# Rescheduling the attention and weight-quantisation phases of a fused adaLN block across the five engines, with one modulation product moved earlier

A Trainium2 kernel in raw Bass, reviewed for correctness before it was run.

## The reference

~~~python
import numpy as np
import jax
import jax.numpy as jnp
def _softmax(x, axis=-1):
    return jax.nn.softmax(x, axis=axis)
def _gelu(x):
    return jax.nn.gelu(x, approximate=True)
def _silu(x):
    return jax.nn.silu(x)
def _sigmoid(x):
    return jax.nn.sigmoid(x)
def _layernorm(x, axis=-1, eps=1e-05):
    m = jnp.mean(x, axis=axis, keepdims=True)
    v = jnp.var(x, axis=axis, keepdims=True)
    return (x - m) / jnp.sqrt(v + eps)
def _scatter_add(tgt, idx, src, axis=0):
    return tgt.at[idx].add(src)
def _segment_sum(src, seg, n):
    return jax.ops.segment_sum(src, seg, n)
kernel_name = 'mk_adaln_d1_jaxref_r8_479349'
def setup_inputs(seed: int=0):
    np.random.seed(seed)
    _w = jnp.asarray
    def _L0_attn_setup():
        import jax, jax.numpy as jnp
        import numpy as np
        B, S, H = (4, 256, 256)
        key = jax.random.key(seed)
        k1, k2, k3 = jax.random.split(key, 3)
        xav_qkv = float(np.sqrt(6.0 / (H + 3 * H)))
        xav_out = float(np.sqrt(6.0 / (H + H)))
        return {'hidden_states': jax.random.normal(k1, (B, S, H), dtype=jnp.float32), 'w_qkv': jax.random.uniform(k2, (3 * H, H), minval=-xav_qkv, maxval=xav_qkv, dtype=jnp.float32), 'b_qkv': jnp.zeros((3 * H,), dtype=jnp.float32), 'w_out': jax.random.uniform(k3, (H, H), minval=-xav_out, maxval=xav_out, dtype=jnp.float32), 'b_out': jnp.zeros((H,), dtype=jnp.float32)}
    _L0_attn_in = _L0_attn_setup()
    def _L0_ffn_setup():
        import jax, jax.numpy as jnp
        import numpy as np
        GROUP_SIZE = 64
        def ternary_quant(w_fp32, g=GROUP_SIZE):
            w = w_fp32.astype(jnp.bfloat16)
            w_g = w.reshape(-1, g)
            scale = jnp.clip(jnp.mean(jnp.abs(w_g), axis=-1, keepdims=True), 1e-08, None)
            q = jnp.clip(jnp.round(w_g / scale), -1, 1)
            w_hat = (q * scale).reshape(w.shape)
            return w + jax.lax.stop_gradient(w_hat - w)
        def rms_norm(x):
            eps = jnp.finfo(x.dtype).eps.astype(jnp.float32)
            xf = x.astype(jnp.float32)
            inv = jax.lax.rsqrt(jnp.mean(xf * xf, axis=-1, keepdims=True) + eps)
            return (xf * inv).astype(x.dtype)
        key = jax.random.key(seed)
        k1, k2, k3 = jax.random.split(key, 3)
        B, S, D = (2, 256, 256)
        H = 4 * D
        x = jax.random.normal(k1, (B, S, D), dtype=jnp.float32).astype(jnp.bfloat16)
        w_gate_up = jax.random.normal(k2, (2 * H, D), dtype=jnp.float32) * 0.02
        w_proj = jax.random.normal(k3, (D, H), dtype=jnp.float32) * 0.02
        return {'x': x, 'w_gate_up': w_gate_up, 'w_proj': w_proj}
    _L0_ffn_in = _L0_ffn_setup()
    _L0_c = _w((lambda *s: np.random.randn(*s).astype(np.float32) * 0.05)(2, 256))
    _L0_wmod = _w((lambda *s: np.random.randn(*s).astype(np.float32) * 0.05)(256, 6 * 256) * 256 ** (-0.5))
    _d = {'L0_attn_hidden_states': _L0_attn_in['hidden_states'], 'L0_attn_w_qkv': _L0_attn_in['w_qkv'], 'L0_attn_b_qkv': _L0_attn_in['b_qkv'], 'L0_attn_w_out': _L0_attn_in['w_out'], 'L0_attn_b_out': _L0_attn_in['b_out'], 'L0_ffn_w_gate_up': _L0_ffn_in['w_gate_up'], 'L0_ffn_w_proj': _L0_ffn_in['w_proj'], 'L0_c': _L0_c, 'L0_wmod': _L0_wmod}
    _x0 = _d['L0_attn_hidden_states']
    _d['L0_attn_hidden_states'] = jax.random.normal(jax.random.fold_in(jax.random.key(seed), 1), (2, 512, 256), dtype=_x0.dtype)
    del _x0
    return _d
def reference(L0_attn_hidden_states, L0_attn_w_qkv, L0_attn_b_qkv, L0_attn_w_out, L0_attn_b_out, L0_ffn_w_gate_up, L0_ffn_w_proj, L0_c, L0_wmod):
    def _L0_attn_ref(hidden_states, w_qkv, b_qkv, w_out, b_out):
        import jax, jax.numpy as jnp
        import numpy as np
        B, S, H = (4, 256, 256)
        Bc, Sc, Hc = hidden_states.shape
        scaling = jnp.sqrt(jnp.asarray(Hc, hidden_states.dtype))
        qkv = jnp.einsum('bsh,oh->bso', hidden_states, w_qkv) + b_qkv
        q, k, v = jnp.split(qkv, 3, axis=-1)
        scores = jnp.einsum('bqh,bkh->bqk', q, k) / scaling
        probs = jax.nn.softmax(scores, axis=-1)
        context = jnp.einsum('bqk,bkh->bqh', probs, v)
        out = jnp.einsum('bsh,oh->bso', context, w_out) + b_out
        return out
    def _L0_ffn_ref(x, w_gate_up, w_proj):
        import jax, jax.numpy as jnp
        import numpy as np
        GROUP_SIZE = 64
        def ternary_quant(w_fp32, g=GROUP_SIZE):
            w = w_fp32.astype(jnp.bfloat16)
            w_g = w.reshape(-1, g)
            scale = jnp.clip(jnp.mean(jnp.abs(w_g), axis=-1, keepdims=True), 1e-08, None)
            q = jnp.clip(jnp.round(w_g / scale), -1, 1)
            w_hat = (q * scale).reshape(w.shape)
            return w + jax.lax.stop_gradient(w_hat - w)
        def rms_norm(x):
            eps = jnp.finfo(x.dtype).eps.astype(jnp.float32)
            xf = x.astype(jnp.float32)
            inv = jax.lax.rsqrt(jnp.mean(xf * xf, axis=-1, keepdims=True) + eps)
            return (xf * inv).astype(x.dtype)
        wq_gu = ternary_quant(w_gate_up)
        gu = jnp.einsum('bsd,hd->bsh', x, wq_gu)
        gate, up = jnp.split(gu, 2, axis=-1)
        h = jax.nn.silu(gate) * up
        hn = rms_norm(h)
        wq_p = ternary_quant(w_proj)
        return jnp.einsum('bsh,dh->bsd', hn, wq_p)
    x = L0_attn_hidden_states
    mod = (_silu(L0_c) @ L0_wmod).reshape(L0_c.shape[0], 6, 1, -1)
    sa, ca, ga, sb, cb, gb = (mod[:, 0], mod[:, 1], mod[:, 2], mod[:, 3], mod[:, 4], mod[:, 5])
    ga = (2 * (ga >= 0) - 1) * jnp.maximum(jnp.abs(ga), 0.25)
    gb = (2 * (gb >= 0) - 1) * jnp.maximum(jnp.abs(gb), 0.25)
    h = _layernorm(x, axis=-1) * (1 + ca) + sa
    x = x + ga * _L0_attn_ref(h, L0_attn_w_qkv, L0_attn_b_qkv, L0_attn_w_out, L0_attn_b_out)
    h = _layernorm(x, axis=-1) * (1 + cb) + sb
    x = x + gb * _L0_ffn_ref(h, L0_ffn_w_gate_up, L0_ffn_w_proj)
    return x
_drawn_inputs = setup_inputs
def setup_inputs(seed=0):
    import zlib
    import numpy as np
    out = dict(_drawn_inputs(seed))
    spreads = {'L0_attn_b_qkv': (0.0, 0.333), 'L0_attn_b_out': (0.0, 0.338)}
    factors = {}
    for name, (base, spread) in spreads.items():
        noise = np.random.default_rng([zlib.crc32(name.encode()), seed]).standard_normal(out[name].shape)
        drawn = base * np.exp(spread * noise) if base else spread * noise
        out[name] = jnp.asarray(drawn.astype(out[name].dtype))
    for name, factor in factors.items():
        out[name] = (out[name] * factor).astype(out[name].dtype)
    return out
~~~

## The kernel before

This version passed the check below.

Parts that the change does not touch are left out, as marked.

~~~python
import concourse.bass as bass
from concourse import mybir
from contextlib import ExitStack
F32 = mybir.dt.float32
F32R = mybir.dt.float32r
BF16 = mybir.dt.bfloat16
FP16 = mybir.dt.float16
ALU = mybir.AluOpType
ACT = mybir.ActivationFunctionType
AX = mybir.AxisListType
P = 128
B, S, D = 2, 512, 256
HID = 4 * D
TB = S // P
NT = B * TB
DC = D // P
HT = HID // P
GROUP = 64
CH = 1024
NG = CH // GROUP
GU_CHUNKS = 2 * HID * D // (P * CH)
PR_CHUNKS = D * HID // (P * CH)
NCH = GU_CHUNKS + PR_CHUNKS
CT = HT // PR_CHUNKS
STAGE = 4
WARM = 5
SCALE = 1.0 / 16.0
LN_EPS = 1e-5
RMS_EPS = 2.0 ** -23
MIN_SCALE = 1.0011717677116394e-08
MAGIC = 1.5 * 2.0 ** 23
SPLIT = 1.0 + 2.0 ** -9
SA, CA, GA, SB, CB, GB = range(6)
RATIO_STEPS = 6
QORDER = [0, 2, 1, 3, 4, 5]
BLOCKS = [(0, 0), (1, 0), (0, 1), (1, 1)]
HIDDEN = [(c, b, t) for c, b in BLOCKS for t in range(CT)]
W_T_AFTER = [2, 3, 4, 6]
W_T_AFTER_HIDDEN = [4, 13]
MS0_AFTER = 9
_ORDER = [
    ("cols", 6), ("A", 0), ("vecs", 1), ("modA", 6), ("woT", 7), ("zT", 0, 0, 4), ("zT", 0, 1, 5),
    ("modG", 6), ("T", 0, 0, 2), ("T", 0, 1, 3), ("M", 0), ("cbo", 6), ("gaB", 4), ("V", 0, 6), ("V", 1, 7),
    ("S", 0, 0), ("S", 1, 1), ("V", 2, 6), ("V", 3, 7), ("zT", 1, 0, 4), ("zT", 1, 1, 5),
    ("T", 1, 0, 2), ("T", 1, 1, 3), ("gcbB", 4), ("V", 4, 6), ("V", 5, 7), ("V", 6, 6), ("V", 7, 7),
]
for _n in range(NT):
    _ORDER.append(("PT", _n, 2 + _n % 2))
    if _n + 2 < NT:
        _ORDER.append(("S", _n + 2, _n % 2))
    _ORDER.append(("PV", _n, 6 + _n % 2))
    if _n == 1:
        _ORDER += [("modB", 4), ("gbB", 5)]
    if _n == 5:
        _ORDER += [("z2T", 0, 0, 4), ("z2T", 0, 1, 5)]
    if _n in W_T_AFTER:
        _ORDER.append(("wT", QORDER[W_T_AFTER.index(_n)], 4 + _n % 2))
for _u in range(len(HIDDEN)):
    _ORDER += [("gate", _u, _u % 2), ("up", _u, 2 + _u % 2)]
    if _u == 2:
        _ORDER += [("z2T", 1, 0, 4), ("z2T", 1, 1, 5)]
    if _u in W_T_AFTER_HIDDEN:
        _ORDER.append(("wT", QORDER[len(W_T_AFTER) + W_T_AFTER_HIDDEN.index(_u)], 4 + _u % 2))
    if _u == MS0_AFTER:
        _ORDER.append(("ms", 0, 4))
for _n in range(NT):
    _ORDER.append(("Y", _n, 6 + _n % 2))
    if _n == 1:
        _ORDER.append(("ms", 1, 5))
USES, BEFORE, _last = {}, {}, {}
for _u in _ORDER:
    _bank, _use = _u[-1], _u[:-1]
    USES[_use] = (_bank, sum(1 for _b, _ in USES.values() if _b == _bank))
    if _bank in _last:
        BEFORE[_use] = _last[_bank]
    _last[_bank] = _use
def build(nc, x_d, wqkv_d, bqkv_d, wout_d, bout_d, wgu_d, wpr_d, c_d, wmod_d, out_d):
    ctx = ExitStack()
    with ctx:
        attention = ExitStack()
        def sb(name, shape, dt=F32, scope=ctx):
            return scope.enter_context(nc.sbuf_tensor(name, shape, dt))
        def sem(name):
            return ctx.enter_context(nc.semaphore(name))
# ... lines 85 to 88 left out
        ones = sb("ones", [P, P])
        rows = sb("rows", [6, D])
        cols = sb("cols_sb", [P, 2, DC, 6])
        ec = sb("ec", [P, 2, B])
        e1 = sb("e1", [P, 2, B])
        rc = sb("rc", [P, 2, B])
        sc = sb("sc", [P, 2, B])
        modc = sb("modc", [P, 6, DC, B])
        gabs = sb("gabs", [P, DC, B])
        gsgn = sb("gsgn", [P, DC, B])
        cbo = sb("cbo", [P, DC])
        gcb = sb("gcb", [P, DC, B])
        diag = sb("diag", [P, 4, P])
# ... lines 102 to 141 left out
        A = sb("A_sb", [P, DC, D], scope=attention)
        M = sb("M_sb", [P, DC, D + 2], scope=attention)
        hT = sb("hT", [P, DC, B, S], scope=attention)
        TT = sb("TT", [P, DC, B, S], scope=attention)
        V = sb("V_sb", [P, NT, D], scope=attention)
# ... lines 147 to 156 left out
        bank = [ctx.enter_context(nc.psum_tensor(f"bank{k}", [P, 512], F32)) for k in range(8)]
# ... lines 158 to 199 left out
        s_cast = sem("s_cast")
        s_ratio = sem("s_ratio")
        s_what = sem("s_what")
        s_tern = sem("s_tern")
# ... lines 204 to 212 left out
        s_out = sem("s_out")
        def written(eng, *use):
            k, n = USES[use]
            eng.wait_ge(bank_written[k], n + 1)
            return bank[k]
        def reader_done(name, *at):
            if name in ("S", "PT", "PV", "V", "gate", "up", "Y", "ms"):
                return {"S": s_prob, "PT": s_probT, "PV": s_res, "V": s_V, "gate": s_sg, "up": s_g,
                        "Y": s_y, "ms": s_msq}[name], at[0] + 1
            if name in ("zT", "T", "z2T"):
                return {"zT": s_hT, "T": s_T, "z2T": s_h2}[name], DC * at[0] + at[1] + 1
            if name == "wT":
                return s_wT, QORDER.index(at[0]) + 1
            return {"cols": (s_cols, 1), "modA": (s_mod, 1), "modG": (s_mod, 2), "modB": (s_mod, 3), "A": (s_A, 1),
                    "woT": (s_woT, 1), "vecs": (s_vecs, 1), "M": (s_M, 1), "cbo": (s_cbo, 1),
                    "gaB": (s_B, 1), "gcbB": (s_B, 2), "gbB": (s_B, 3)}[name]
        def added(u):
            return sum(1 for c, b, t in HIDDEN[:u + 1] if c * CT + t)
        block = ctx.enter_context(nc.Block())
        @block.sync
        def _(sp):
            x_v = x_d.rearrange("b (p i) d -> b p (i d)", p=P)
            wmod_v = wmod_d.rearrange("(p k) n -> p k n", p=P)
            wqkv_v = wqkv_d.rearrange("(m p j) d -> p m (j d)", m=3, p=P)
            wqkv_s = wqkv[:, :, :, :].rearrange("p m j d -> p m (j d)")
            def load_x(b):
                for half in range(2):
                    i = TB // 2 * half
                    sp.dma_start(x[:, b * TB + i:b * TB + i + 2, :].rearrange("p i d -> p (i d)"),
                                 x_v[b, :, i * D:(i + 2) * D]).then_inc(d_x[2 * b + half], 16)
            sp.dma_start(wqkv_s[:, 0:2, :], wqkv_v[:, 0:2, :]).then_inc(d_wqk, 16)
            load_x(0)
            sp.dma_start(wmod[:, :, 0:2 * D], wmod_v[:, :, 0:2 * D]).then_inc(d_modA, 16)
            sp.dma_start(wout[:, :, :], wout_d.rearrange("(o p) d -> p o d", p=P)).then_inc(d_wout, 16)
            sp.dma_start(wmod[:, :, 2 * D:3 * D], wmod_v[:, :, 2 * D:3 * D]).then_inc(d_modG, 16)
            sp.dma_start(wqkv_s[:, 2, :], wqkv_v[:, 2, :]).then_inc(d_wv, 16)
            load_x(1)
            gu_v = wgu_d.rearrange("(c p t) d -> c p (t d)", p=P, t=CT)
            pr_v = wpr_d.rearrange("(o p) h -> o p h", p=P)
            for k, c in enumerate(QORDER):
                if k == 2:
                    sp.dma_start(wmod[:, :, 3 * D:6 * D], wmod_v[:, :, 3 * D:6 * D]).then_inc(d_modB, 16)
                if k >= STAGE:
                    sp.wait_ge(s_cast, k - STAGE + 1)
                src = gu_v[c] if c < GU_CHUNKS else pr_v[c - GU_CHUNKS]
                sp.dma_start(raw[:, k % STAGE, :], src).then_inc(d_w[k], 16)
            out_v = out_d.rearrange("b (p i) d -> b p (i d)", p=P)
            for n in range(0, NT, 2):
                sp.wait_ge(s_out, n + 2)
                b, i = n // TB, n % TB
                sp.dma_start(out_v[b, :, i * D:(i + 2) * D],
                             x[:, n:n + 2, :].rearrange("p i d -> p (i d)")).then_inc(d_out, 16)
            sp.wait_ge(d_out, 16 * NT // 2)
        @block.gpsimd
        def _(pool):
# ... lines 268 to 273 left out
            pool.wait_ge(s_pool, 2)
            pool.tensor_scalar(identb[:, :], ident[:, :], 1.0, None, ALU.mult).then_inc(s_const, 1)
            chain = [2]
            def link(ins):
                chain[0] += 1
                ins.then_inc(s_pool, 1)
                pool.wait_ge(s_pool, chain[0])
            pool.wait_ge(s_const, 3)
            def rstd_of(b):
                t = slice(b * TB, b * TB + TB)
                pool.wait_ge(s_mv, b + 1)
                link(pool.tensor_scalar(ve[:, t], mv[:, t, 1], LN_EPS, None, ALU.add))
                pool.tensor_tensor(rstd[:, t], ve[:, t], nhalf[:, t], ALU.pow).then_inc(s_rstd, 1)
            def add_bias(n):
                pool.wait_ge(s_B, 2)
                pool.wait_ge(s_z, n + 1)
                pool.tensor_tensor(x[:, n, :], x[:, n, :], gcbB[:, n // TB, :], ALU.add).then_inc(s_xb, 1)
            def rstd2_of(n):
                pool.wait_ge(s_mv2, n + 1)
                link(pool.tensor_scalar(ve2[:, n:n + 1], mv2[:, n, 1:2], LN_EPS, None, ALU.add))
                pool.tensor_tensor(rstd2[:, n:n + 1], ve2[:, n:n + 1], nhalf[:, n:n + 1],
                                   ALU.pow).then_inc(s_rstd2, 1)
            def rms_of(b):
                t = slice(b * TB, b * TB + TB)
                pool.wait_ge(s_msq, b + 1)
                pool.tensor_tensor(rms[:, t], msq[:, t], nhalf[:, t], ALU.pow).then_inc(s_rms, 1)
            def straight_through(k, step):
                w, t = wq[:, QORDER[k], :], what[:, k % 2, :]
                if step == 0:
                    pool.wait_ge(s_what, k + 1)
                    pool.tensor_tensor(t, t, w, ALU.subtract).then_inc(s_tern, 1)
                else:
                    pool.wait_ge(s_tern, 2 * k + 1)
                    pool.tensor_tensor(w, w, t, ALU.add).then_inc(s_tern, 1)
            rstd_of(0)
            rstd_of(1)
            add_bias(0)
            straight_through(0, 0)
            straight_through(0, 1)
            add_bias(1)
            straight_through(1, 0)
            straight_through(1, 1)
            for n in range(NT):
                if n + 2 < NT:
                    add_bias(n + 2)
                rstd2_of(n)
                k = 2 + n // 2
                if n < 6 and n % 2:
                    straight_through(k, 0)
                    straight_through(k, 1)
            for u, (c, b, t) in enumerate(HIDDEN):
                if u in (5, 9):
                    straight_through(5, u // 9)
                if c * CT + t == 0:
                    continue
                pool.wait_ge(s_sq, u + 1)
                ins = pool.tensor_tensor(acc[:, b, :], acc[:, b, :], sq[:, u % 2, :], ALU.add)
                ins.then_inc(s_acc, 1)
                pool.wait_ge(s_acc, added(u))
                if u == MS0_AFTER + 1:
                    rms_of(0)
            rms_of(1)
        @block.scalar
        def _(act):
            act.dma_start(rows[0:2, :], c_d).then_inc(d_rows, 16)
            act.dma_start(rows[2:5, :], bqkv_d.rearrange("(r d) -> r d", r=3)).then_inc(d_rows, 16)
            act.dma_start(rows[5:6, :], bout_d.rearrange("(r d) -> r d", r=1)).then_inc(d_rows, 16)
            act.wait_ge(s_cols, 1)
            act.activation(ec[:, :, :], cols[:, 0, :, 0:2], ACT.Exp, scale=-1.0).then_inc(s_ec, 1)
            def h_chunk(b, dc):
                ps = written(act, "zT", b, dc)
                if b == 0 and dc == 0:
                    act.wait_ge(s_modA, 1)
                ins = act.activation(hT[:, dc, b, :], ps[:, :], ACT.Identity, bias=modc[:, SA, dc, b:b + 1],
                                     scale=modc[:, CA, dc, b:b + 1])
                ins.then_inc(s_hT, 1)
            def t_chunk(b, dc):
                ps = written(act, "T", b, dc)
                if b == 0 and dc == 0:
                    act.wait_ge(s_vecs, 1)
                ins = act.activation(TT[:, dc, b, :], ps[:, :], ACT.Identity, bias=uk[:, dc:dc + 1])
                ins.then_inc(s_T, 1)
            def spread(name, dst):
                ps = written(act, name)
                ins = act.activation(dst[:, :, :].rearrange("p b d -> p (b d)"), ps[:, :], ACT.Copy)
                ins.then_inc(s_B, 1)
            def exponentials(n):
                ps = written(act, "S", n)
                act.wait_ge(s_nb, n + 1)
                if n >= 2:
                    written(act, "PT", n - 2)
                ins = act.activation(prob[:, n % 2, :], ps[:, :], ACT.Exp, bias=nbias[:, n:n + 1],
                                     scale=SCALE, accum_out=rsum[:, n:n + 1])
                ins.then_inc(s_prob, 1)
            def prob_t(n):
                ps = written(act, "PT", n)
                if n >= 2:
                    written(act, "PV", n - 2)
                ins = act.activation(probT[:, n % 2, :, :].rearrange("p k q -> p (k q)"), ps[:, :], ACT.Copy)
                ins.then_inc(s_probT, 1)
            def cast(k):
                act.wait_ge(d_w[k], 16)
                act.activation(wq[:, QORDER[k], :], raw[:, k % STAGE, :], ACT.Copy).then_inc(s_cast, 1)
            def h2_chunk(b, dc):
                ps = written(act, "z2T", b, dc)
                if b == 0 and dc == 0:
                    act.wait_ge(s_modB, 1)
                if b == 1:
                    act.wait_ge(s_lo, dc + 1)
                ins = act.activation(h2[:, dc, :], ps[:, :], ACT.Identity, bias=modc[:, SB, dc, b:b + 1],
                                     scale=modc[:, CB, dc, b:b + 1])
                ins.then_inc(s_h2, 1)
                act.wait_ge(s_h2, DC * b + dc + 1)
                act.activation(h2hi[:, dc, b, :], h2[:, dc, :], ACT.Copy).then_inc(s_hi, 1)
            def w_t(c):
                ps = written(act, "wT", c)[:, :].bitcast(BF16)
                if c < GU_CHUNKS:
                    dst = wguT[:, c, :, :, :].rearrange("p d t h -> p (d t h)")
                    ins = act.activation(dst, ps, ACT.Copy)
                else:
                    oc = c - GU_CHUNKS
                    ins = act.activation(wprT[:, :, oc * P:(oc + 1) * P],
                                         ps.rearrange("p (h o) -> p h o", h=HT), ACT.Copy)
                ins.then_inc(s_wT, 1)
            ps = written(act, "woT")
            act.activation(woT[:, :, :].rearrange("p j o -> p (j o)"), ps[:, :], ACT.Copy).then_inc(s_woT, 1)
            h_chunk(0, 0)
            h_chunk(0, 1)
            t_chunk(0, 0)
            t_chunk(0, 1)
            ps = written(act, "M")
            act.activation(M[:, :, 0:D], ps[:, :].rearrange("p (c o) -> p c o", c=DC), ACT.Copy).then_inc(s_M, 1)
            spread("gaB", gaB)
            cast(0)
            cast(1)
            h_chunk(1, 0)
            h_chunk(1, 1)
            exponentials(0)
            t_chunk(1, 0)
            t_chunk(1, 1)
            spread("gcbB", gcbB)
            exponentials(1)
            cast(2)
            for n in range(NT):
                prob_t(n)
                if n + 2 < NT:
                    exponentials(n + 2)
                if n < NCH - 3:
                    cast(n + 3)
                if n == 2:
                    spread("gbB", gbB)
                if n - 1 in W_T_AFTER:
                    w_t(QORDER[W_T_AFTER.index(n - 1)])
                if n == 6:
                    h2_chunk(0, 0)
                    h2_chunk(0, 1)
            def silu(u):
                ps = written(act, "gate", u)
                if u >= 2:
                    act.wait_ge(s_g, u - 1)
                ins = act.activation(sg[:, u % 2, :], ps[:, :], ACT.Silu)
                ins.then_inc(s_sg, 1)
            def halves(u):
                c, b, t = HIDDEN[u]
                act.wait_ge(s_g, u + 1)
                act.activation(ghi[:, b, c * CT + t, :], g32[:, u % 2, :], ACT.Copy).then_inc(s_ghi, 1)
                if c * CT + t == 0:
                    dst = acc[:, b, :]
# ... lines 442 to 447 left out
            for u in range(1, len(HIDDEN) + 1):
                if u - 2 in W_T_AFTER_HIDDEN:
                    w_t(QORDER[len(W_T_AFTER) + W_T_AFTER_HIDDEN.index(u - 2)])
                if u < len(HIDDEN):
                    silu(u)
# ... lines 453 to 457 left out
        def _(dve):
            chain = [0]
            def link(ins):
                chain[0] += 1
                ins.then_inc(s_dve, 1)
                dve.wait_ge(s_dve, chain[0])
            def stats_of(b):
                for i in range(TB):
                    n = b * TB + i
# ... lines 467 to 470 left out
                for n in range(b * TB, b * TB + TB):
                    last = dve.bn_aggr(mv[:, n, :], stats[:, n, :])
                last.then_inc(s_mv, 1)
            def normalise(b):
                dve.wait_ge(s_rstd, b + 1)
                for n in range(b * TB, b * TB + TB):
                    dve.tensor_scalar(z[:, n, :], x[:, n, :], mv[:, n, 0:1], rstd[:, n:n + 1],
                                      ALU.subtract, ALU.mult).then_inc(s_z, 1)
            def gate(j):
                link(dve.scalar_tensor_tensor(gabs[:, :, :], modc[:, j, :, :], -1.0, modc[:, j, :, :],
                                              ALU.mult, ALU.max))
                link(dve.tensor_scalar(gabs[:, :, :], gabs[:, :, :], 0.25, None, ALU.max))
                link(dve.tensor_scalar(gsgn[:, :, :], modc[:, j, :, :], 0.0, 2.0, ALU.is_ge, ALU.mult))
                link(dve.scalar_tensor_tensor(modc[:, j, :, :], gsgn[:, :, :], -1.0, gabs[:, :, :],
                                              ALU.add, ALU.mult))
            def diagonals(dst, src):
                for b in range(B):
                    for oc in range(DC):
                        last = dve.tensor_scalar(dst[:, b * DC + oc, :], ident[:, :], src[:, oc, b:b + 1],
                                                 None, ALU.mult)
                last.then_inc(s_diag, 1)
            def values(n):
                ps = written(dve, "V", n)
                if n == 0:
                    dve.wait_ge(s_B, 1)
                dve.tensor_scalar(cqs[:, n:n + 1], ps[:, D:D + 1], bqbk[:, 0:1], SCALE, ALU.add, ALU.mult)
                ins = dve.tensor_tensor(V[:, n, :], ps[:, 0:D], gaB[:, n // TB, :], ALU.mult)
                ins.then_inc(s_V, 1)
            def maximum(n):
                ps = written(dve, "S", n)
                link(dve.reduce_max(rowmax[:, n:n + 1], ps[:, :], AX.X))
                link(dve.tensor_scalar(smax[:, n:n + 1], rowmax[:, n:n + 1], SCALE, cqs[:, n:n + 1],
                                       ALU.mult, ALU.add))
                dve.tensor_scalar(nbias[:, n:n + 1], smax[:, n:n + 1], -1.0, cqs[:, n:n + 1],
                                  ALU.mult, ALU.add).then_inc(s_nb, 1)
            def residual(n):
                dve.wait_ge(s_prob, n + 1)
                link(dve.reciprocal(rinv[:, n:n + 1], rsum[:, n:n + 1]))
                ps = written(dve, "PV", n)
                dve.wait_ge(s_xb, n + 1)
                ins = dve.scalar_tensor_tensor(x[:, n, :], ps[:, 0:D], rinv[:, n:n + 1], x[:, n, :],
                                               ALU.mult, ALU.add)
                ins.then_inc(s_res, 1)
                dve.wait_ge(s_res, n + 1)
                link(dve.bn_stats(stats2[:, n, :], x[:, n, :]))
                dve.bn_aggr(mv2[:, n, :], stats2[:, n, :]).then_inc(s_mv2, 1)
            def normalise2(n):
                dve.wait_ge(s_rstd2, n + 1)
                dve.tensor_scalar(z[:, n, :], x[:, n, :], mv2[:, n, 0:1], rstd2[:, n:n + 1],
                                  ALU.subtract, ALU.mult).then_inc(s_z2, 1)
            def each_of(v, c):
                return v[:, c, :].unsqueeze(2).to_broadcast([P, NG, GROUP])
            def groups(v):
                return v.rearrange("p (g n) -> p g n", n=GROUP)
            def ratio(k):
                c = QORDER[k]
                w = wq[:, c, :]
                done_steps = RATIO_STEPS * k
                dve.wait_ge(s_cast, k + 1)
                dve.tensor_reduce(gsum[:, c, :], groups(w), AX.X, ALU.add, apply_absolute_value=True)\
                   .then_inc(s_ratio, 1)
                dve.wait_ge(s_ratio, done_steps + 1)
                dve.tensor_scalar(gscale[:, c, :], gsum[:, c, :], 1.0 / GROUP, MIN_SCALE, ALU.mult, ALU.max)\
                   .then_inc(s_ratio, 1)
                dve.wait_ge(s_ratio, done_steps + 2)
                dve.reciprocal(ginv[:, c, :], gscale[:, c, :]).then_inc(s_ratio, 1)
                dve.wait_ge(s_ratio, done_steps + 3)
                if k >= 2:
                    dve.wait_ge(s_what, k - 1)
                dve.scalar_tensor_tensor(groups(quant[:, k % 2, :]), groups(w), 1.0 / SPLIT, each_of(ginv, c),
                                         ALU.mult, ALU.mult).then_inc(s_ratio, 1)
                q = quant[:, k % 2, :]
                dve.wait_ge(s_ratio, done_steps + 4)
                dve.tensor_scalar(q, q, MAGIC, MAGIC, ALU.add, ALU.subtract).then_inc(s_ratio, 1)
                dve.wait_ge(s_ratio, done_steps + 5)
                dve.tensor_scalar(q, q, 1.0, -1.0, ALU.min, ALU.max).then_inc(s_ratio, 1)
            def scaled(k):
                dve.wait_ge(s_ratio, RATIO_STEPS * (k + 1))
                if k >= 2:
                    dve.wait_ge(s_tern, 2 * (k - 1))
                dve.tensor_tensor(groups(what[:, k % 2, :]), groups(quant[:, k % 2, :]),
                                  each_of(gscale, QORDER[k]), ALU.mult).then_inc(s_what, 1)
            def modulation(part, first, last, ready=None):
                ps = written(dve, ("modA", "modG", "modB")[part])
                ins = dve.tensor_copy(modc[:, first:last, :, :].rearrange("p j c b -> p (j c b)"),
                                      ps[:, 0:(last - first) * DC * B])
                ins.then_inc(s_mod, 1)
                dve.wait_ge(s_mod, part + 1)
                if ready is not None:
                    slot = first + 1
                    dve.tensor_scalar(modc[:, slot, :, :], modc[:, slot, :, :], 1.0, None, ALU.add)\
                       .then_inc(ready, 1)
            def lower(b):
                for dc in range(DC):
                    dve.wait_ge(s_hi, DC * b + dc + 1)
                    dve.tensor_tensor(h2lo[:, dc, b, :], h2[:, dc, :], h2hi[:, dc, b, :].bitcast(F32),
                                      ALU.subtract).then_inc(s_lo, 1)
            ps = written(dve, "cols")
            ins = dve.tensor_copy(cols[:, :, :, :].rearrange("p a k r -> p (a k r)"), ps[:, 0:24])
            ins.then_inc(s_cols, 1)
            dve.wait_ge(s_ec, 1)
            link(dve.tensor_scalar(e1[:, :, :], ec[:, :, :], 1.0, None, ALU.add))
            link(dve.reciprocal(rc[:, :, :], e1[:, :, :]))
            dve.tensor_tensor(sc[:, :, :], cols[:, 0, :, 0:2], rc[:, :, :], ALU.mult).then_inc(s_sc, 1)
            dve.tensor_copy(bqr[:, :, :], cols[:, 0, :, 2:3].to_broadcast([P, 2, P])).then_inc(s_bqr, 1)
            ps = written(dve, "A")
            dve.tensor_copy(A[:, :, :].rearrange("p c e -> p (c e)"), ps[:, :]).then_inc(s_A, 1)
            stats_of(0)
            ps = written(dve, "vecs")
            dve.tensor_copy(uk[:, :], ps[:, 0:2])
            dve.tensor_copy(M[:, :, D:D + 1].rearrange("p c o -> p (c o)"), ps[:, 2:4])
            dve.tensor_copy(bqbk[:, :], ps[:, 4:5]).then_inc(s_vecs, 1)
            modulation(0, SA, CA + 1, s_modA)
            normalise(0)
            modulation(1, GA, GA + 1)
            gate(GA)
            diagonals(diag, modc[:, GA, :, :])
            stats_of(1)
            normalise(1)
            ps = written(dve, "cbo")
            dve.tensor_tensor(cbo[:, :], ps[:, 0:DC], cols[:, 1, :, 5], ALU.add).then_inc(s_cbo, 1)
            dve.wait_ge(s_cbo, 1)
            for oc in range(DC):
                last = dve.tensor_scalar(gcb[:, oc, :], modc[:, GA, oc, :], cbo[:, oc:oc + 1], None, ALU.mult)
            link(last)
            diagonals(diag2, gcb[:, :, :])
            values(0)
            values(1)
            maximum(0)
            maximum(1)
            values(2)
            values(3)
            ratio(0)
            scaled(0)
            for n in range(TB, NT):
                values(n)
                if n == TB:
                    ratio(1)
            for n in range(NT):
                if n + 2 < NT:
                    maximum(n + 2)
                if n == 0:
                    scaled(1)
                if n == 1:
                    modulation(2, SB, GB + 1, s_modB)
                    gate(GB)
                    dve.wait_ge(s_B, 1)
                    diagonals(diag, modc[:, GB, :, :])
                residual(n)
                if n >= 1:
                    normalise2(n - 1)
                k = 2 + n // 2
                if k < NCH and n % 2 == 0:
                    ratio(k)
                elif k < NCH:
                    scaled(k)
                if n == 6:
                    lower(0)
            normalise2(NT - 1)
            def product(u):
                ps = written(dve, "up", u)
                dve.wait_ge(s_sg, u + 1)
                if u >= 2:
                    dve.wait_ge(s_ghi, u - 1)
                    dve.wait_ge(s_sq, u - 1)
                    dve.wait_ge(s_glo, u - 1)
                ins = dve.tensor_tensor(g32[:, u % 2, :], ps[:, :], sg[:, u % 2, :], ALU.mult)
                ins.then_inc(s_g, 1)
            def rest(u):
                c, b, t = HIDDEN[u]
                dve.wait_ge(s_ghi, u + 1)
                dve.tensor_tensor(glo[:, b, c * CT + t, :], g32[:, u % 2, :],
                                  ghi[:, b, c * CT + t, :].bitcast(F32), ALU.subtract).then_inc(s_glo, 1)
            def mean_squares(b):
                ps = written(dve, "ms", b)
                dve.tensor_scalar(msq[:, b * TB:b * TB + TB], ps[:, 0:TB], 1.0 / HID, RMS_EPS,
                                  ALU.mult, ALU.add).then_inc(s_msq, 1)
            product(0)
            for u in range(1, len(HIDDEN) + 1):
# ... lines 650 to 656 left out
            for n in range(NT):
                b = n // TB
                ps = written(dve, "Y", n)
                if n % TB == 0:
                    dve.wait_ge(s_rms, b + 1)
                dve.scalar_tensor_tensor(y[:, n % 2, :], ps[:, 0:D], rms[:, n:n + 1], gbB[:, b, :],
                                         ALU.mult, ALU.mult).then_inc(s_y, 1)
                if n == 1:
                    mean_squares(1)
                dve.wait_ge(s_y, n + 1)
                dve.tensor_tensor(x[:, n, :], x[:, n, :], y[:, n % 2, :], ALU.add).then_inc(s_out, 1)
        @block.tensor
        def _(pe):
# ... lines 670 to 676 left out
            def z_t(name, b, dc, ready):
# ... lines 678 to 682 left out
                done(ins, name, b, dc)
            def modulation(name, first, last):
                ps = take(name)
                for s in range((last - first) * DC):
# ... lines 687 to 691 left out
            def q_keys(b, ec_):
# ... lines 693 to 697 left out
                done(ins, "T", b, ec_)
            def values(n):
                b, i = n // TB, n % TB
                ps = take("V", n)
# ... lines 702 to 734 left out
            def w_t(c):
                ps = take("wT", c)[:, :].bitcast(BF16)
                pe.wait_ge(s_tern, 2 * (QORDER.index(c) + 1))
                for j in range(CH // P):
                    if c < GU_CHUNKS:
# ... lines 740 to 749 left out
            pe.wait_ge(s_const, 3)
            pe.wait_ge(d_rows, 48)
            ps = take("cols")
            for a in range(2):
# ... lines 754 to 776 left out
            pe.wait_ge(d_modA, 16)
            modulation("modA", SA, CA + 1)
            ps = take("woT")
            pe.wait_ge(d_wout, 16)
            for j in range(2):
                for oc in range(DC):
                    ins = pe.transpose(ps[:, j * D + oc * P:j * D + (oc + 1) * P], wout[:, oc, j:D:2],
                                       ident[:, :])
            done(ins, "woT")
            z_t("zT", 0, 0, s_z)
            z_t("zT", 0, 1, s_z)
            pe.wait_ge(d_modG, 16)
            modulation("modG", GA, GA + 1)
            pe.wait_ge(s_A, 1)
            pe.wait_ge(s_hT, DC)
            q_keys(0, 0)
# ... lines 793 to 800 left out
            done(ins, "M")
            ps = take("cbo")
            for oc in range(DC):
                for j in range(2):
                    ins = pe.matmul(ps[:, oc:oc + 1], woT[:, j, oc * P:(oc + 1) * P], cols[:, 0, j, 4:5],
                                    start=(j == 0), stop=(j == 1))
            done(ins, "cbo")
            spread("gaB", diag, 1)
            pe.wait_ge(s_M, 1)
            pe.wait_ge(s_vecs, 1)
            values(0)
            values(1)
            scores(0)
            scores(1)
            values(2)
            values(3)
            z_t("zT", 1, 0, s_z)
            z_t("zT", 1, 1, s_z)
            q_keys(1, 0)
            q_keys(1, 1)
            spread("gcbB", diag2, 2)
            for n in range(TB, NT):
                values(n)
            for n in range(NT):
                prob_t(n)
                if n + 2 < NT:
                    scores(n + 2)
                context(n)
                if n == 1:
                    pe.wait_ge(d_modB, 16)
                    modulation("modB", SB, GB + 1)
                    spread("gbB", diag, 3)
                if n == 5:
                    z_t("z2T", 0, 0, s_z2)
                    z_t("z2T", 0, 1, s_z2)
                if n in W_T_AFTER:
                    w_t(QORDER[W_T_AFTER.index(n)])
            def hidden(name, u, c, b, t):
                ps = take(name, u)
                for dc in range(DC):
                    for h, half in enumerate((h2hi, h2lo)):
                        ins = pe.matmul(ps[:, :], wguT[:, c, dc, t, :], half[:, dc, b, :],
                                        start=(dc == 0 and h == 0), stop=(dc == DC - 1 and h == 1))
                done(ins, name, u)
            last_of = [max(u for u, h in enumerate(HIDDEN) if h[1] == b) for b in range(B)]
            def squares(b):
                ps = take("ms", b)
                pe.wait_ge(s_acc, added(last_of[b]))
                for i in range(TB):
                    ins = pe.matmul(ps[:, i:i + 1], acc[:, b, i * P:(i + 1) * P], ones[:, 0:1],
                                    start=True, stop=True)
                done(ins, "ms", b)
            for u, (c, b, t) in enumerate(HIDDEN):
                if t == 0:
                    if b == 0:
                        pe.wait_ge(s_wT, 2 * c + 2)
                    if c == 0:
                        pe.wait_ge(s_lo, DC * (b + 1))
                hidden("gate", u, c, b, t)
                hidden("up", u, c + PR_CHUNKS, b, t)
                if u == 2:
                    z_t("z2T", 1, 0, s_z2)
                    z_t("z2T", 1, 1, s_z2)
                if u in W_T_AFTER_HIDDEN:
                    w_t(QORDER[len(W_T_AFTER) + W_T_AFTER_HIDDEN.index(u)])
                if u == MS0_AFTER:
                    squares(0)
            pe.wait_ge(s_wT, NCH)
            for n in range(NT):
                b, i = n // TB, n % TB
# ... lines 871 to 873 left out
                for ht in range(HT):
                    for h, half in enumerate((ghi, glo)):
                        ins = pe.matmul(ps[:, 0:D], half[:, b, ht, i * P:(i + 1) * P], wprT[:, ht, :],
                                        start=(ht == 0 and h == 0), stop=(ht == HT - 1 and h == 1))
                done(ins, "Y", n)
                if n == 1:
                    squares(1)
_INS = ["L0_attn_hidden_states", "L0_attn_w_qkv", "L0_attn_b_qkv", "L0_attn_w_out", "L0_attn_b_out",
        "L0_ffn_w_gate_up", "L0_ffn_w_proj", "L0_c", "L0_wmod"]
_OUT = ((B, S, D), "float32")
def kernel(**inputs):
# ... lines 885 to 890 left out
    for name in _INS:
        a = _np.ascontiguousarray(inputs[name])
        arrays[f"in_{name}"] = a
        args.append(nc.dram_tensor(f"in_{name}", a.shape, _mybir.dt.from_np(a.dtype), kind="ExternalInput").ap())
    out = nc.dram_tensor("out", _OUT[0], _mybir.dt.from_np(_np.dtype(_OUT[1])), kind="ExternalOutput").ap()
# ... lines 896 to 899 left out
~~~

## The change

The change shortens the critical path without altering the arithmetic. The small `rows` loads move to the SP queue, the PSUM copy of `A` moves from the vector to the scalar engine, and weight casts start earlier. The ternary quantisation step is split into `means` and `rounded` so the vector engine can interleave it with the attention work. The modulation product `modB` is computed before the attention loop in bank 5, so its gate and diagonals are ready when `gbB` is spread, and two more warm-up matmuls are issued.

~~~diff
--- before.py
+++ after.py
@@ -22,9 +22,9 @@
 PR_CHUNKS = D * HID // (P * CH)
 NCH = GU_CHUNKS + PR_CHUNKS
 CT = HT // PR_CHUNKS
 STAGE = 4
-WARM = 5
+WARM = 7
 SCALE = 1.0 / 16.0
 LN_EPS = 1e-5
 RMS_EPS = 2.0 ** -23
 MIN_SCALE = 1.0011717677116394e-08
@@ -42,16 +42,17 @@
     ("cols", 6), ("A", 0), ("vecs", 1), ("modA", 6), ("woT", 7), ("zT", 0, 0, 4), ("zT", 0, 1, 5),
     ("modG", 6), ("T", 0, 0, 2), ("T", 0, 1, 3), ("M", 0), ("cbo", 6), ("gaB", 4), ("V", 0, 6), ("V", 1, 7),
     ("S", 0, 0), ("S", 1, 1), ("V", 2, 6), ("V", 3, 7), ("zT", 1, 0, 4), ("zT", 1, 1, 5),
     ("T", 1, 0, 2), ("T", 1, 1, 3), ("gcbB", 4), ("V", 4, 6), ("V", 5, 7), ("V", 6, 6), ("V", 7, 7),
+    ("modB", 5),
 ]
 for _n in range(NT):
     _ORDER.append(("PT", _n, 2 + _n % 2))
     if _n + 2 < NT:
         _ORDER.append(("S", _n + 2, _n % 2))
     _ORDER.append(("PV", _n, 6 + _n % 2))
     if _n == 1:
-        _ORDER += [("modB", 4), ("gbB", 5)]
+        _ORDER.append(("gbB", 5))
     if _n == 5:
         _ORDER += [("z2T", 0, 0, 4), ("z2T", 0, 1, 5)]
     if _n in W_T_AFTER:
         _ORDER.append(("wT", QORDER[W_T_AFTER.index(_n)], 4 + _n % 2))
@@ -239,8 +240,11 @@
                 for half in range(2):
                     i = TB // 2 * half
                     sp.dma_start(x[:, b * TB + i:b * TB + i + 2, :].rearrange("p i d -> p (i d)"),
                                  x_v[b, :, i * D:(i + 2) * D]).then_inc(d_x[2 * b + half], 16)
+            sp.dma_start(rows[0:2, :], c_d).then_inc(d_rows, 16)
+            sp.dma_start(rows[2:5, :], bqkv_d.rearrange("(r d) -> r d", r=3)).then_inc(d_rows, 16)
+            sp.dma_start(rows[5:6, :], bout_d.rearrange("(r d) -> r d", r=1)).then_inc(d_rows, 16)
             sp.dma_start(wqkv_s[:, 0:2, :], wqkv_v[:, 0:2, :]).then_inc(d_wqk, 16)
             load_x(0)
             sp.dma_start(wmod[:, :, 0:2 * D], wmod_v[:, :, 0:2 * D]).then_inc(d_modA, 16)
             sp.dma_start(wout[:, :, :], wout_d.rearrange("(o p) d -> p o d", p=P)).then_inc(d_wout, 16)
@@ -316,12 +320,11 @@
             for n in range(NT):
                 if n + 2 < NT:
                     add_bias(n + 2)
                 rstd2_of(n)
-                k = 2 + n // 2
-                if n < 6 and n % 2:
-                    straight_through(k, 0)
-                    straight_through(k, 1)
+                if n in (0, 2, 4):
+                    straight_through(2 + n // 2, 0)
+                    straight_through(2 + n // 2, 1)
             for u, (c, b, t) in enumerate(HIDDEN):
                 if u in (5, 9):
                     straight_through(5, u // 9)
                 if c * CT + t == 0:
@@ -334,11 +337,8 @@
                     rms_of(0)
             rms_of(1)
         @block.scalar
         def _(act):
-            act.dma_start(rows[0:2, :], c_d).then_inc(d_rows, 16)
-            act.dma_start(rows[2:5, :], bqkv_d.rearrange("(r d) -> r d", r=3)).then_inc(d_rows, 16)
-            act.dma_start(rows[5:6, :], bout_d.rearrange("(r d) -> r d", r=1)).then_inc(d_rows, 16)
             act.wait_ge(s_cols, 1)
             act.activation(ec[:, :, :], cols[:, 0, :, 0:2], ACT.Exp, scale=-1.0).then_inc(s_ec, 1)
             def h_chunk(b, dc):
                 ps = written(act, "zT", b, dc)
@@ -394,33 +394,36 @@
                     oc = c - GU_CHUNKS
                     ins = act.activation(wprT[:, :, oc * P:(oc + 1) * P],
                                          ps.rearrange("p (h o) -> p h o", h=HT), ACT.Copy)
                 ins.then_inc(s_wT, 1)
+            ps = written(act, "A")
+            act.activation(A[:, :, :].rearrange("p c e -> p (c e)"), ps[:, :], ACT.Copy).then_inc(s_A, 1)
             ps = written(act, "woT")
             act.activation(woT[:, :, :].rearrange("p j o -> p (j o)"), ps[:, :], ACT.Copy).then_inc(s_woT, 1)
             h_chunk(0, 0)
             h_chunk(0, 1)
+            cast(0)
+            cast(1)
             t_chunk(0, 0)
             t_chunk(0, 1)
             ps = written(act, "M")
             act.activation(M[:, :, 0:D], ps[:, :].rearrange("p (c o) -> p c o", c=DC), ACT.Copy).then_inc(s_M, 1)
             spread("gaB", gaB)
-            cast(0)
-            cast(1)
             h_chunk(1, 0)
             h_chunk(1, 1)
             exponentials(0)
             t_chunk(1, 0)
             t_chunk(1, 1)
             spread("gcbB", gcbB)
             exponentials(1)
             cast(2)
+            cast(3)
             for n in range(NT):
                 prob_t(n)
                 if n + 2 < NT:
                     exponentials(n + 2)
-                if n < NCH - 3:
-                    cast(n + 3)
+                if n + 4 < NCH:
+                    cast(n + 4)
                 if n == 2:
                     spread("gbB", gbB)
                 if n - 1 in W_T_AFTER:
                     w_t(QORDER[W_T_AFTER.index(n - 1)])
@@ -521,26 +524,25 @@
             def each_of(v, c):
                 return v[:, c, :].unsqueeze(2).to_broadcast([P, NG, GROUP])
             def groups(v):
                 return v.rearrange("p (g n) -> p g n", n=GROUP)
-            def ratio(k):
-                c = QORDER[k]
-                w = wq[:, c, :]
-                done_steps = RATIO_STEPS * k
+            def means(k):
+                c, done_steps = QORDER[k], RATIO_STEPS * k
                 dve.wait_ge(s_cast, k + 1)
-                dve.tensor_reduce(gsum[:, c, :], groups(w), AX.X, ALU.add, apply_absolute_value=True)\
-                   .then_inc(s_ratio, 1)
+                dve.tensor_reduce(gsum[:, c, :], groups(wq[:, c, :]), AX.X, ALU.add,
+                                  apply_absolute_value=True).then_inc(s_ratio, 1)
                 dve.wait_ge(s_ratio, done_steps + 1)
                 dve.tensor_scalar(gscale[:, c, :], gsum[:, c, :], 1.0 / GROUP, MIN_SCALE, ALU.mult, ALU.max)\
                    .then_inc(s_ratio, 1)
                 dve.wait_ge(s_ratio, done_steps + 2)
                 dve.reciprocal(ginv[:, c, :], gscale[:, c, :]).then_inc(s_ratio, 1)
+            def rounded(k):
+                c, q, done_steps = QORDER[k], quant[:, k % 2, :], RATIO_STEPS * k
                 dve.wait_ge(s_ratio, done_steps + 3)
                 if k >= 2:
                     dve.wait_ge(s_what, k - 1)
-                dve.scalar_tensor_tensor(groups(quant[:, k % 2, :]), groups(w), 1.0 / SPLIT, each_of(ginv, c),
+                dve.scalar_tensor_tensor(groups(q), groups(wq[:, c, :]), 1.0 / SPLIT, each_of(ginv, c),
                                          ALU.mult, ALU.mult).then_inc(s_ratio, 1)
-                q = quant[:, k % 2, :]
                 dve.wait_ge(s_ratio, done_steps + 4)
                 dve.tensor_scalar(q, q, MAGIC, MAGIC, ALU.add, ALU.subtract).then_inc(s_ratio, 1)
                 dve.wait_ge(s_ratio, done_steps + 5)
                 dve.tensor_scalar(q, q, 1.0, -1.0, ALU.min, ALU.max).then_inc(s_ratio, 1)
@@ -572,59 +574,61 @@
             link(dve.tensor_scalar(e1[:, :, :], ec[:, :, :], 1.0, None, ALU.add))
             link(dve.reciprocal(rc[:, :, :], e1[:, :, :]))
             dve.tensor_tensor(sc[:, :, :], cols[:, 0, :, 0:2], rc[:, :, :], ALU.mult).then_inc(s_sc, 1)
             dve.tensor_copy(bqr[:, :, :], cols[:, 0, :, 2:3].to_broadcast([P, 2, P])).then_inc(s_bqr, 1)
-            ps = written(dve, "A")
-            dve.tensor_copy(A[:, :, :].rearrange("p c e -> p (c e)"), ps[:, :]).then_inc(s_A, 1)
             stats_of(0)
             ps = written(dve, "vecs")
             dve.tensor_copy(uk[:, :], ps[:, 0:2])
             dve.tensor_copy(M[:, :, D:D + 1].rearrange("p c o -> p (c o)"), ps[:, 2:4])
             dve.tensor_copy(bqbk[:, :], ps[:, 4:5]).then_inc(s_vecs, 1)
             modulation(0, SA, CA + 1, s_modA)
             normalise(0)
+            stats_of(1)
             modulation(1, GA, GA + 1)
             gate(GA)
             diagonals(diag, modc[:, GA, :, :])
-            stats_of(1)
             normalise(1)
+            means(0)
             ps = written(dve, "cbo")
             dve.tensor_tensor(cbo[:, :], ps[:, 0:DC], cols[:, 1, :, 5], ALU.add).then_inc(s_cbo, 1)
-            dve.wait_ge(s_cbo, 1)
-            for oc in range(DC):
-                last = dve.tensor_scalar(gcb[:, oc, :], modc[:, GA, oc, :], cbo[:, oc:oc + 1], None, ALU.mult)
-            link(last)
-            diagonals(diag2, gcb[:, :, :])
             values(0)
             values(1)
             maximum(0)
             maximum(1)
             values(2)
             values(3)
-            ratio(0)
+            dve.wait_ge(s_cbo, 1)
+            for oc in range(DC):
+                last = dve.tensor_scalar(gcb[:, oc, :], modc[:, GA, oc, :], cbo[:, oc:oc + 1], None, ALU.mult)
+            link(last)
+            diagonals(diag2, gcb[:, :, :])
+            rounded(0)
             scaled(0)
-            for n in range(TB, NT):
-                values(n)
-                if n == TB:
-                    ratio(1)
+            means(1)
+            values(4)
+            values(5)
+            rounded(1)
+            scaled(1)
+            values(6)
+            values(7)
+            modulation(2, SB, GB + 1, s_modB)
+            gate(GB)
+            dve.wait_ge(s_B, 1)
+            diagonals(diag, modc[:, GB, :, :])
+            means(2)
+            rounded(2)
             for n in range(NT):
                 if n + 2 < NT:
                     maximum(n + 2)
-                if n == 0:
-                    scaled(1)
-                if n == 1:
-                    modulation(2, SB, GB + 1, s_modB)
-                    gate(GB)
-                    dve.wait_ge(s_B, 1)
-                    diagonals(diag, modc[:, GB, :, :])
+                if n in (0, 2, 4, 7):
+                    scaled({0: 2, 2: 3, 4: 4, 7: 5}[n])
                 residual(n)
                 if n >= 1:
                     normalise2(n - 1)
-                k = 2 + n // 2
-                if k < NCH and n % 2 == 0:
-                    ratio(k)
-                elif k < NCH:
-                    scaled(k)
+                if n in (0, 2, 5):
+                    means({0: 3, 2: 4, 5: 5}[n])
+                if n in (1, 3, 6):
+                    rounded({1: 3, 3: 4, 6: 5}[n])
                 if n == 6:
                     lower(0)
             normalise2(NT - 1)
             def product(u):
@@ -820,16 +824,16 @@
             q_keys(1, 1)
             spread("gcbB", diag2, 2)
             for n in range(TB, NT):
                 values(n)
+            pe.wait_ge(d_modB, 16)
+            modulation("modB", SB, GB + 1)
             for n in range(NT):
                 prob_t(n)
                 if n + 2 < NT:
                     scores(n + 2)
                 context(n)
                 if n == 1:
-                    pe.wait_ge(d_modB, 16)
-                    modulation("modB", SB, GB + 1)
                     spread("gbB", diag, 3)
                 if n == 5:
                     z_t("z2T", 0, 0, s_z2)
                     z_t("z2T", 0, 1, s_z2)
~~~

## The check

The check is the build for the chip, then a run in the instruction-level simulator with its race detector on. The run must end, and the outputs must be finite and agree with the reference within bounds. The ways it can end:

A. it passes
B. a data race: two accesses to the same memory (SBUF, PSUM or DRAM) that nothing orders, a PSUM bank conflict among them
C. a semaphore race: a wait that different increments can meet, or an increment or clear that is not ordered with a wait and can change what the wait sees
D. deadlock or hang: instructions wait on each other for ever, whether the build finds the cycle, the simulator stops, or the run times out
E. NaN or inf turns up in an output or on the way
F. wrong values: finite, but they differ from the reference by more than the check allows
G. a read of memory that was never written or still holds another tile's data, or an access out of bounds
H. the build refuses the kernel: no space, an operand or instruction that the hardware rules do not allow, or a check of the builder such as low-precision accumulation
I. the chip stops the program with an error

## The review, before the run

The riskiest item is `s_ratio`, whose waits are absolute counts (`RATIO_STEPS * k`). `means(k)` must supply counts 6k+1 to 6k+3 and `rounded(k)` counts 6k+4 to 6k+6.
- The vector program runs means/rounded 0, 1 and 2 before the loop. Inside it come `means(3)` n=0, `rounded(3)` n=1, `means(4)` n=2, `rounded(4)` n=3, `means(5)` n=5 and `rounded(5)` n=6, which is strictly ascending.
- `scaled(k)` waits for 6(k+1) and always falls between `rounded(k)` and `means(k+1)`: n=0, 2, 4, 7 for k=2 to 5. No wait can be met by the wrong increment.

Two-slot buffers:
- `quant[:, k % 2]` is overwritten by `rounded(k)` after `s_what >= k-1`, so `scaled(k-2)` has read it.
- `what[:, k % 2]` is overwritten by `scaled(k)` after `s_tern >= 2*(k-1)`, so both steps of `straight_through(k-2)` are finished.
- `wq` is rewritten by GpSimd only after `s_what >= k+1`, which follows `rounded(k)`.

Vector against GpSimd, for a cycle:
- GpSimd runs `straight_through(2)`, `(3)`, `(4)` at n=0, 2, 4 and needs `s_what` 3, 4, 5. The vector engine supplies these at n=0, 2, 4, ahead of `residual(n)`.
- `scaled(2)` to `scaled(5)` need `s_tern` 2, 4, 6, 8. These come from `straight_through(0)` and `(1)` before the GpSimd loop and `(2)`, `(3)` at n=0, 2.
- `residual(n)` needs `s_xb >= n+1`, and `add_bias(n)` runs two GpSimd trips earlier. `normalise2(n-1)` waits for `rstd2_of(n-1)`, which at worst sits behind a `straight_through` already fed.
- PE `w_t` needs `s_tern` 2, 4, 6, 8 at n=2, 3, 4, 6 and 10 at u=4. All come from earlier GpSimd work.

Casts:
- `cast(4)` and `cast(5)` run at n=0 and 1. Their loads wait for `s_cast` 1 and 2, given by `cast(0)` and `cast(1)`.
- `means(0)` waits for `cast(0)`, which follows the A and woT copies and `h_chunk(0, *)`. Those depend on vector work issued before `means(0)`.
- `means(2)` needs `cast(2)`, which follows `exponentials(1)`. The required `maximum(1)` and `diag2` come earlier.

Bank 5 now runs zT01, zT11, modB, gbB, wT in both `_ORDER` and the PE program.
- modB waits for `s_hT >= 4`, its reader waits for bank count 3, and gbB waits for `s_mod >= 3`.
- Bank 4 goes from gcbB to the n=2 wT, guarded by `s_B >= 2`.
- PE reaches modB after V7, which needs only `s_V >= 6`. The vector engine reaches `modulation(2)` after `values(7)`, so neither blocks the other.

`diag` is rewritten for GB after `dve.wait_ge(s_B, 1)`. ACT increments that after copying the finished gaB product, so PE has read the old diagonals. `s_diag` order stays GA, diag2, GB, matching PE counts 1, 2, 3. `gate(GB)` follows the `s_mod` wait, and `gabs`/`gsgn` reuse is linked.

`A` is now written by ACT after bank 0's first write. PE waits for `s_A` before `q_keys`, and M's reuse of bank 0 has `s_A` as its reader condition. The scalar engine may read PSUM (the Trainium skill, "PSUM — Partial Sum Buffer"), and the copy stays fp32.

`d_rows` still receives 48, and its only visible wait is for 48. Delayed `gcb` retains its `s_cbo` wait and link. `stats_of(1)` depends only on its x loads.

Early writes to `raw`, `wq` and `quant` could matter if they aliased attention storage. The visible attention tiles were already live when the earlier version wrote those buffers, so such aliasing would already have raced.

The arithmetic is unchanged. Least trust belongs to the omitted warm-up code using `WARM`, and to omitted allocations around the earlier `cast(0)`. Nothing visible makes seven warm-ups special.

Chances: A 91%, B 3%, C 1%, D 2%, E 0.5%, F 1%, G 0.5%, H 0.8%, I 0.2%.

Forecast: A

## The result

The version passed the check.

## An earlier try

An earlier version of this change deadlocked:

~~~text
DeadlockException: Deadlock detected!
simulate(): machine quiescent with 23 timeline(s) still parked — deadlock:
  core 0 I-103: parked on SemWait { wait: SyncWait { sync_type: semaphore, id: 147, ant_name: Some("s_B"), wait_mode: sem_ge_imm, wait_value: Some(2), wait_reg: None }, receive_overhead_ns: 8 }
  core 0 I-1084: parked on DeviceAcquire { device: Engine { engine: PE, component: WAIT_STAGE }, role: OTHER, parts: DeviceParts { mask: 65535, mode: 0 } }
  core 0 I-1084: parked on SemWait { wait: SyncWait { sync_type: semaphore, id: 137, ant_name: Some("s_cbo"), wait_mode: sem_ge_imm, wait_value: Some(1), wait_reg: None }, receive_overhead_ns: 29 }
  core 0 I-1085: parked on DeviceAcquire { device: Engine { engine: PE, component: WAIT_STAGE }, role: OTHER, parts: DeviceParts { mask: 65535, mode: 0 } }
  core 0 I-1087: parked on DeviceAcquire { device: Engine { engine: PE, component: WAIT_STAGE }, role: OTHER, parts: DeviceParts { mask: 65535, mode: 0 } }
  core 0 I-1088: parked on DeviceAcquire { device: Engine { engine: PE, component: WAIT_STAGE }, role: OTHER, parts: DeviceParts { mask: 65535, mode: 0 } }
[cut]
~~~

From that version to this one:

~~~diff
--- before.py
+++ after.py
@@ -582,26 +582,26 @@
             dve.tensor_copy(bqbk[:, :], ps[:, 4:5]).then_inc(s_vecs, 1)
             modulation(0, SA, CA + 1, s_modA)
             normalise(0)
             stats_of(1)
             modulation(1, GA, GA + 1)
             gate(GA)
             diagonals(diag, modc[:, GA, :, :])
             normalise(1)
             means(0)
+            ps = written(dve, "cbo")
+            dve.tensor_tensor(cbo[:, :], ps[:, 0:DC], cols[:, 1, :, 5], ALU.add).then_inc(s_cbo, 1)
             values(0)
             values(1)
             maximum(0)
             maximum(1)
             values(2)
             values(3)
-            ps = written(dve, "cbo")
-            dve.tensor_tensor(cbo[:, :], ps[:, 0:DC], cols[:, 1, :, 5], ALU.add).then_inc(s_cbo, 1)
             dve.wait_ge(s_cbo, 1)
             for oc in range(DC):
                 last = dve.tensor_scalar(gcb[:, oc, :], modc[:, GA, oc, :], cbo[:, oc:oc + 1], None, ALU.mult)
             link(last)
             diagonals(diag2, gcb[:, :, :])
             rounded(0)
             scaled(0)
             means(1)
             values(4)
~~~

## Which parts matter

Each of these was run through the same check:

- the change without its part at lines 243 to 398 (from `sp.dma_start(wqkv_s[:, 0:2, :], wqkv_v[:, 0:2, :]).then_inc(d_wqk, 16)`) of the kernel before: deadlocked ("DeadlockException: Deadlock detected! / simulate(): machine quiescent with 6 timeline(s) still parked — deadlock: /   core 0 I-100: parked on SemWait { wait: SyncWait { sync_type: semaphore, id: 147, ant_name: Some("s_B"), wait_mode: sem_ge_imm, wait_value: Some(2), wait_reg: None }, receive_overhead_ns: 8 }")

## Why

The pass shows the new order ends, races nowhere the detector looks, and agrees with the reference. The places below carry that result.

**Bank 6 between `cbo` and `V 0`.** This decided the earlier try.
- The uses of bank 6 run cols, modA, modG, cbo, V 0, so `BEFORE` makes cbo the use that V 0 follows. `reader_done` gives `s_cbo` at 1 for it.
- On PE, cbo comes first, then `spread("gaB", diag, 1)`, then `values(0)`.
- On the vector engine, the earlier try had `values(0)` to `values(3)` first and the cbo read, which carries `.then_inc(s_cbo, 1)`, after them.
- PE therefore waited for `s_cbo` before writing V 0. The vector engine waited in `values(0)` for that write, the fifth on bank 6. The tool shows a PE timeline parked on `s_cbo` with `wait_value: Some(1)`.
- The passing version moves only the two cbo lines above `values(0)`. The `gcb` products and `diagonals(diag2, ...)` can stay late, because PE needs them only at `spread("gcbB", diag2, 2)`, after `values(3)`.
- The parked `s_B` wait for 2 matches `pool.wait_ge(s_B, 2)` in `add_bias`. It is a consequence: gcbB was never spread.

**`A` changes owner.** The vector copy is deleted and the scalar engine gains `.then_inc(s_A, 1)`.
- PE waits with `pe.wait_ge(s_A, 1)` before `q_keys(0, 0)`, and M reuses bank 0 under the same count.
- The part left out covers lines 243 to 398. Counting from the hunk header, the new copy is inserted before line 398, so that run has neither copy and nothing increments `s_A`.
- This is a missing producer, not a cycle. By the code, PE stops before `q_keys`, gaB and gcbB never come, and GpSimd waits for `s_B` at 2. The one printed line is such a wait.
- That run also reverted the `rows` loads and the GpSimd schedule. Read against the code, neither needs to stop the kernel, but they were not run separately.

**`s_ratio` and the two-slot buffers.** All `means` and `rounded` calls increment one counter against absolute waits.
- Their order stays means k, rounded k, means k+1, so counts 6k+1 to 6k+6 belong to chunk k.
- Starting `means(k+1)` before `rounded(k)` would leave the counter at 6k+4 while `means(k+1)` waits for 6k+7, so by the code the vector engine would hang there (not run).
- `dve.wait_ge(s_what, k - 1)` guards `quant`, and `dve.wait_ge(s_tern, 2 * (k - 1))` guards `what`.
- `scaled(4)` at n=4 needs `s_tern` at 6, which GpSimd gives at its trip n=0.

**`modB` before the loop.** Bank 5 runs zT 0 1, zT 1 1, modB, gbB.
- modB follows `s_hT` at 4, its reader waits for the third write, and gbB follows `s_mod` at 3.
- PE and the vector engine both moved. If PE had kept it after `context(1)`, the vector engine would wait in `modulation(2, ...)` ahead of `maximum(2)`. `exponentials(2)` needs `maximum(2)`, and the scalar engine runs it before `prob_t(1)`. If `context(1)` needs that copy, as the scalar engine's `written(act, "PV", n - 2)` before it reuses a `probT` slot suggests, the kernel would hang (not run).
- `diag` is overwritten only after `dve.wait_ge(s_B, 1)`, when gaB has been copied out.

The evidence does not settle whether `WARM = 7` matters, whether any step is faster, or what the omitted lines allow beyond this one run.

## On a chip

Nothing shown ran on a chip, so the gain in time and the effect of seven warm-up steps are open. The Trainium skill's "PSUM — Partial Sum Buffer" says two engines accessing one bank and quadrant at the same time raise an error rather than wait, so moving the `A` copy to the scalar engine and `modB` to bank 5 rests on the visible semaphores also holding under real timing.

## The review in hindsight

The forecast was right. The deciding step was walking each engine's order against the counters: `s_ratio` in ascending sixes, `s_what` and `s_tern` between the vector engine and GpSimd, and the bank 5 sequence. Those counts hold as written.

There is one real gap. The review says "Delayed `gcb` retains its `s_cbo` wait and link" and stops there. It checks the consumer of `cbo` in SBUF, but never asks whether the read that frees bank 6 still precedes `values(0)`. That was a narrow place in the change: moving two lines below `values(3)` deadlocked the earlier try.

The `_ORDER` entries `("cbo", 6), ("gaB", 4), ("V", 0, 6)`, with `"cbo": (s_cbo, 1)` in `reader_done`, show the constraint without a run.

The `A` paragraph names the new writer and both waiters, which is what the left-out run tests. It does not say that the scalar copy is now the only source of `s_A`. Its least-trusted places, `WARM` and the omitted allocations, turned out harmless in this run; the tight spot was in visible code.

## What to carry to other kernels

When an in-order engine's work is reshuffled, check each PSUM read for the bank it frees as well as for the value it yields. List the bank's uses in writer order and confirm that the reader engine drains each use before it waits for the next one on that bank.
When a copy that has a semaphore of its own moves between engines, confirm that exactly one producer of that semaphore remains; if none does, a waiter far downstream may be the one the tool prints.
Late consumers of a drained value may be able to move further than the drain itself; check what waits on them.
